# A change to a kernel

A Trainium2 kernel in raw Bass for eight cores. Each change is traced through the code before it is run; then its result is given, and at the end why.

## The inputs

From the reference program:

~~~python
kernel_name = 'mk_macaron_d2_jaxref_r8_9ea596'
~~~

The reference program's inputs, by name, type and shape, before any split over the cores:

~~~text
L0_attn_x: float32 [32, 256, 128]
L0_attn_w_qkv: float32 [384, 128]
L0_attn_w_proj: float32 [128, 128]
L0_attn_b_proj: float32 [128]
L0_ffn_W_r: float32 [128, 128]
L0_ffn_W_k: float32 [128, 128]
L0_ffn_W_v: float32 [128, 128]
L0_ffn_mu_r: float32 [128]
L0_ffn_mu_k: float32 [128]
L1_attn_W_qkv: float32 [128, 3072]
L1_attn_b_qkv: float32 [3072]
L1_attn_W_out: float32 [1024, 128]
L1_attn_b_out: float32 [128]
L1_ffn_weight: float32 [128, 128]
L1_ffn_alpha: float32 [1]
L1_ffn_bias: float32 [128]
~~~

## The kernel

This version passes the check below. Parts that the changes do not touch are left out, as marked.

~~~python
from contextlib import ExitStack
import numpy as np
import concourse.bass as bass
import concourse.mybir as mybir
from concourse.bass_utils import run_bass_kernel_spmd
F32 = mybir.dt.float32
F32R = mybir.dt.float32r
ALU = mybir.AluOpType
ACT = mybir.ActivationFunctionType
AX_X = mybir.AxisListType.X
CORES = 8
BATCH, S, C = 32, 256, 128
NB = BATCH // CORES
P = 128
J = S // P
H, D = 16, 64
# ... lines 17 to 31 left out
NEVER = 1e6
DVE_PIECES = (0, 1, 3, 4, 5)
NORM, UPDATE = "dve", "dve"
WARM_GAP, WARM_SHARE = 0.374, 0.02
# ... lines 36 to 43 stand in the diff
        eng.wait_ge(sem, value)
class Pair:
    def __init__(self, n):
        self.n = n
        self.b, self.pr = divmod(n, PAIRS)
        self.slot = n % 2
        self.at = n % SLOTS
# ... lines 51 to 55 left out
def macaron_kernel(nc, x_in, w_qkv0, w_proj0, b_proj0, W_r, W_k, W_v, mu_r, mu_k,
                   W_qkv1, b_qkv1, W_out1, b_out1, w_tern, alpha, bias_tern, pos_t, x_out):
    ctx = ExitStack()
    with ctx:
        def sb(name, shape, dt=F32):
            return ctx.enter_context(nc.sbuf_tensor(name, shape, dt))
        def sem(name):
            return ctx.enter_context(nc.semaphore(name))
        def sems(prefix, names):
            return {n: sem(f"{prefix}_{n}") for n in names.split()}
        x = sb("x", [P, NB, J, C])
        ident, ones = sb("ident", [P, P]), sb("ones", [P, P])
# ... lines 68 to 72 left out
        FR, FK, FV, WQ, WK, WV, WP, TW = range(8)
# ... lines 74 to 92 left out
        nmax0, den0, rden0 = (sb(n, [P, NB, J]) for n in ("nmax0", "den0", "rden0"))
        wqk_hi, wqk_lo = sb("wqk_hi", [P, 2, HD], F32R), sb("wqk_lo", [P, 2, HD], F32R)
        wvo_hi, wvo_lo = sb("wvo_hi", [P, H, C], F32R), sb("wvo_lo", [P, H, C], F32R)
        wout = sb("wout", [P, PAIRS, C])
        bqkv = sb("bqkv", [P, 3, PAIRS])
# ... lines 98 to 112 stand in the diff
        w1_raw = sb("w1_raw", [P, 3 * HD])
        p1 = w1_raw[:, 0:4 * J * S].rearrange("p (s h c q) -> p s h c q", s=2, h=2, c=J)
        banks = [ctx.enter_context(nc.psum_tensor(f"bank{i}", [P, 512], F32)) for i in range(8)]
        def halves(b, w=C):
            return banks[b][:, 0:J * w].rearrange("p (j c) -> p j c", j=J)
        def two(ap):
            return ap.rearrange("p (j c) -> p j c", j=J)
        def in_order(ap):
            return ap.rearrange("c (p j) -> c j p", j=J)
        u = sems("setup", "consts_ready ident_zeroed x_loaded0 x_loaded ffn_w_loaded attn0_w_loaded tern_w_loaded "
# ... lines 123 to 129 stand in the diff
        N_CONSTS = 4
        MU_BANK, FR_BANK, FKV_BANK, ATTN0_BANK, TERN_BANK, BQKV_BANK = 2, 6, 3, 3, 3, 3
        def setup_sync(sp):
            sp.dma_start(x_flat[:, 0, :], xin_v[:, 0, :]).then_inc(u["x_loaded0"], 16)
            for k, w in ((FR, W_r), (FV, W_v)):
                sp.dma_start(w_raw[:, k, :], w).then_inc(u["ffn_w_loaded"], 16)
            sp.dma_start(x_flat[:, 1:NB, :], xin_v[:, 1:NB, :]).then_inc(u["x_loaded"], 16)
            sp.dma_start(w_raw[:, WQ:WV + 1, :], w_qkv0.rearrange("(k p) c -> p k c", p=P)
                         ).then_inc(u["attn0_w_loaded"], 16)
            sp.dma_start(w_raw[:, WP, :], w_proj0).then_inc(u["attn0_w_loaded"], 16)
            sp.dma_start(w_raw[:, TW, :], w_tern).then_inc(u["tern_w_loaded"], 16)
            sp.dma_start(alpha_b[:, :], alpha.rearrange("(o c) -> o c", o=1).to_broadcast([P, 1])
                         ).then_inc(u["tern_w_loaded"], 16)
            for row, b in ((bproj_b, b_proj0), (btern_b, bias_tern), (bout_b, b_out1)):
                sp.dma_start(row[:, :], b.rearrange("(o c) -> o c", o=1).to_broadcast([P, C])
                             ).then_inc(u["bias_loaded"], 16)
            sp.dma_start(bqkv_rows[:, :], b_qkv1.rearrange("(r c) -> r c", c=P)).then_inc(u["attn1_b_loaded"], 16)
            for half in range(2):
# ... lines 148 to 158 stand in the diff
            act.dma_start(w_raw[:, FK, :], W_k).then_inc(u["ffn_w_loaded"], 16)
        def setup_pool(pool):
            pool.memset(ident[:, :], 0.0).then_inc(u["ident_zeroed"], 1)
            pool.wait_ge(u["ident_zeroed"], 1)
            pool.affine_select(out=ident[:, :], in_=ident[:, :], compare_op=ALU.not_equal, fill=1.0, base=0,
                               pattern=[[-1, P]], channel_multiplier=1).then_inc(u["consts_ready"], 1)
            pool.memset(ones[:, :], 1.0).then_inc(u["consts_ready"], 1)
            pool.memset(minus_half[:, :], -0.5).then_inc(u["consts_ready"], 1)
# ... lines 167 to 173 stand in the diff
                pe.transpose(banks[MU_BANK][:, 0:P], ident[:, :], ident[:, :])
            pe.wait_ge(u["ffn_w_loaded"], 16 * 5)
            pe.transpose(banks[MU_BANK][:, 0:2], mu_rows[:, :], ident[0:2, 0:2]).then_inc(u["mu_ready"], 1)
            pe.transpose(banks[FR_BANK][:, 0:P], w_raw[:, FR, :], ident[:, :]).then_inc(u["ffn_wT_ready"], 1)
            for i, k in enumerate((FK, FV)):
                mm = pe.transpose(banks[FKV_BANK][:, i * P:(i + 1) * P], w_raw[:, k, :], ident[:, :])
# ... lines 180 to 190 stand in the diff
            dve.tensor_scalar(mu[:, 2:4], banks[MU_BANK][:, 0:2], -1.0, 1.0, ALU.mult, ALU.add).then_inc(u["mu_ready"], 1)
            dve.wait_ge(u["mu_ready"], 3)
            dve.wait_ge(u["ffn_wT_ready"], 1)
            for out, share in ((wT[:, FR, :], mu[:, 0:1]), (wr_prev[:, :], mu[:, 2:3])):
                dve.tensor_scalar(out, banks[FR_BANK][:, 0:P], share, None, ALU.mult).then_inc(u["ffn_w_ready"], 1)
        def setup_act(act):
            act.wait_ge(u["mu_ready"], 3)
            act.wait_ge(u["ffn_wT_ready"], 2)
            for out, share in ((wT[:, FK, :], mu[:, 1:2]), (wk_prev[:, :], mu[:, 3:4])):
                act.activation(out, banks[FKV_BANK][:, 0:P], ACT.Copy, scale=share).then_inc(u["ffn_w_ready"], 1)
            act.activation(wT[:, FV, :], banks[FKV_BANK][:, P:2 * P], ACT.Copy, scale=0.25).then_inc(u["ffn_w_ready"], 1)
        N_FFN_W = 5
        def attn0_w_pe(pe):
# ... lines 204 to 206 left out
            for i, k in enumerate((WV, WP)):
                mm = pe.transpose(banks[ATTN0_BANK][:, (i + 1) * P:(i + 2) * P], w_raw[:, k, :], ident[:, :])
            mm.then_inc(u["attn0_wT_ready"], 1)
# ... lines 210 to 214 left out
        def attn0_w_act(act):
            at = banks[ATTN0_BANK]
            act.wait_ge(u["attn0_wT_ready"], 1)
            act.activation(w_A[:, :], at[:, 0:P], ACT.Copy, scale=ATTN0_SCALE).then_inc(u["attn0_w_ready"], 1)
            act.copy(wT[:, WV:WP + 1, :].rearrange("p k c -> p (k c)"), at[:, P:3 * P]).then_inc(u["attn0_w_ready"], 1)
# ... lines 220 to 239 left out
        def tern_turn_pe(pe):
            pe.wait_ge(u["tern_chain"], 7)
            pe.transpose(banks[TERN_BANK][:, 0:P], tern_w[:, :], ident[:, :]).then_inc(u["tern_wT_ready"], 1)
        def tern_turned_act(act):
            act.wait_ge(u["tern_wT_ready"], 1)
            act.activation(wT[:, TW, :], banks[TERN_BANK][:, 0:P], ACT.Copy, scale=0.5).then_inc(u["tern_w_ready"], 1)
# ... lines 246 to 253 left out
        def w1_hi_act(i):
            def run(act):
                cols, (hi, _) = w1_piece(i)
                act.wait_ge(u["attn1_w_loaded"], 16)
                act.copy(hi, w1_raw[:, cols]).then_inc(u["w1_hi"], 1)
            return run
        def w1_lo(i):
            def run(eng):
                cols, (hi, lo) = w1_piece(i)
                eng.wait_ge(u["w1_hi"], i + 1)
                eng.tensor_tensor(lo, w1_raw[:, cols], hi.bitcast(F32), ALU.subtract).then_inc(u["w1_lo"], 1)
            return run
        VO_BANK, HALF_PAIRS = 3, PAIRS // 2
# ... lines 267 to 269 left out
        def vo_turn_pe(half):
            def run(pe):
# ... lines 272 to 276 left out
                for i in range(HALF_PAIRS):
                    at = 2 * HD + (half * HALF_PAIRS + i) * P
                    mm = pe.transpose(banks[VO_BANK][:, i * P:(i + 1) * P], w1_raw[:, at:at + P], ident[:, :])
                mm.then_inc(u["vo_turned"], 1)
# ... lines 281 to 287 left out
        def vo_pe(i):
            def run(pe):
# ... lines 290 to 295 left out
                for k in range(HALF_PAIRS):
                    mm = pe.matmul(banks[VO_BANK][:, k * P:(k + 1) * P], wvT[r, half * HALF_PAIRS + k, :],
                                   wout[r, half * HALF_PAIRS + k, :], start=True, stop=True)
                mm.then_inc(u["vo_ready"], 1)
# ... lines 300 to 313 left out
        def v_ones_pool(pool):
            pool.memset(v1[:, :, :, C:VW], 1.0).then_inc(u["v_ones"], 1)
        def bqkv_pe(pe):
            pe.wait_ge(u["tern_w_ready"], 1)
            pe.wait_ge(u["attn1_b_loaded"], 16 * 4)
            pe.transpose(banks[BQKV_BANK][:, 0:3 * PAIRS], bqkv_rows[:, :],
                         ident[0:3 * PAIRS, 0:3 * PAIRS]).then_inc(u["bqkv_T_ready"], 1)
# ... lines 321 to 324 left out
        def bv_rows_pe(pe):
            pe.wait_ge(u["bqk_ready"], 1)
            for i in range(PAIRS):
                mm = pe.matmul(banks[BQKV_BANK][:, P:2 * P], bqkv[:, 2, i:i + 1].to_broadcast([P, P]), wout[:, i, :],
                               start=(i == 0), stop=(i == PAIRS - 1))
            mm.then_inc(u["bv_rows_ready"], 1)
        def bout_dve(dve):
            dve.wait_ge(u["bias_loaded"], 16 * 3)
            dve.wait_ge(u["bv_rows_ready"], 1)
            dve.tensor_tensor(bout_b[:, :], bout_b[:, :], banks[BQKV_BANK][:, P:2 * P],
                              ALU.add).then_inc(u["bout_ready"], 1)
# ... lines 336 to 346 left out
        def ln_deviation(pool, q, s):
            pool.wait_ge(q["moments"], J * (s + 1))
            pool.tensor_scalar(var_eps[:, s, :], moments[:, s, :, 1], EPS, None, ALU.add).then_inc(q["var_ready"], 1)
# ... lines 350 to 356 left out
        def add_bias(pool, q, s, row):
            pool.tensor_tensor(x[:, s], x[:, s], row[:, :].unsqueeze(1).to_broadcast([P, J, C]),
                               ALU.add).then_inc(q["bias_added"], 1)
        def turn_tokens(pe, q, s, out):
            for j in range(J):
                pe.wait_ge(q["xn_ready"], J * s + j + 1)
                mm = pe.transpose(out[:, j, :], xn[:, s, j, :], ident[:, :])
# ... lines 364 to 374 left out
        def ffn_layer(at, q, before):
# ... lines 376 to 382 left out
            def pe(eng, step, s):
# ... lines 384 to 392 left out
                elif step == "gates":
                    if shared(s, at):
                        eng.wait_ge(q["relu_ready"], s + 1)
                    for j in range(J):
                        eng.matmul(two(bank_b(s, at))[:, j, :], xT[:, s, 1 + j::J], wT[:, FR, :], start=True, stop=False)
                        mm = eng.matmul(two(bank_b(s, at))[:, j, :], xT[:, s, j:S:J], wr_prev[:, :], start=False, stop=True)
                    mm.then_inc(q["r_ready"], 1)
                elif step == "values":
                    eng.wait_ge(q["kact_ready"], s + 1)
                    for j in range(J):
                        mm = eng.matmul(two(bank_a(s, at))[:, j, :], kact[:, s, j::J], wT[:, FV, :], start=True, stop=True)
# ... lines 404 to 453 left out
        def attn0_layer(at, q, before):
# ... lines 455 to 459 left out
            def pe(eng, step, s):
                A, B = CHAIN_BANKS[s][at]
# ... lines 462 to 464 left out
                elif step == "queries":
# ... lines 466 to 468 left out
                    eng.matmul(bank_b(s, at), w_A[:, :], xT[:, s, 1:1 + S], start=True, stop=True).then_inc(q["xA_ready"], 1)
                elif step == "values":
                    for c in range(J):
                        mm = eng.matmul(two(bank_a(s, at))[:, c, :], xT[:, s, 1 + c * P:1 + (c + 1) * P], wT[:, WV, :],
                                        start=True, stop=True)
                    mm.then_inc(q["v_ready"], 1)
                elif step == "scores":
# ... lines 476 to 478 left out
                    for j in range(J):
                        mm = eng.matmul(halves(B, S)[:, j, :], xA[:, s, j * P:(j + 1) * P], xT[:, s, 1:1 + S],
                                        start=True, stop=True)
                    mm.then_inc(q["s_ready"], 1)
                elif step == "mix":
# ... lines 484 to 486 left out
                    for j in range(J):
                        eng.wait_ge(q["share_ready"], J * s + j + 1)
                        for c in range(J):
                            mm = eng.matmul(halves(A, S)[:, c, j * P:(j + 1) * P],
                                            prob[:, s, j * S + c * P:j * S + (c + 1) * P],
                                            shares[:, s, j * C:(j + 1) * C], start=True, stop=True)
                    mm.then_inc(q["mix_ready"], 1)
                elif step == "weigh":
                    eng.wait_ge(q["mixed"], s + 1)
                    for c in range(J):
                        mm = eng.matmul(bank_b(s, at), v0[:, s, c * P:(c + 1) * P], mixed[:, s, c * S:(c + 1) * S],
                                        start=(c == 0), stop=(c == J - 1))
                    mm.then_inc(q["y_ready"], 1)
            def act(eng, step, s):
                A, B = CHAIN_BANKS[s][at]
                if step == "turned":
                    eng.wait_ge(q["t_ready"], s + 1)
                    eng.copy(in_order(xT[:, s, 1:1 + S]), two(bank_a(s, at))).then_inc(q["xT_ready"], 1)
                elif step == "queries":
# ... lines 506 to 508 left out
                    eng.copy(xA[:, s, :], bank_b(s, at)).then_inc(q["xA_copied"], 1)
                elif step == "values":
                    eng.wait_ge(q["v_ready"], s + 1)
                    eng.copy(v0[:, s, :], bank_a(s, at)).then_inc(q["v_copied"], 1)
                elif step in ("exp 0", "exp 1"):
                    j = int(step[-1])
                    eng.wait_ge(q["max_ready"], s + 1)
                    eng.activation(prob[:, s, j * S:(j + 1) * S], halves(B, S)[:, j, :], ACT.Exp,
                                   bias=nmax0[:, s, j:j + 1], accum_out=den0[:, s, j:j + 1]).then_inc(q["exp_ready"], 1)
                elif step == "mixed":
                    eng.wait_ge(q["mix_ready"], s + 1)
                    eng.copy(mixed[:, s, :], banks[A][:, :]).then_inc(q["mixed"], 1)
            def dve(eng, step, s):
# ... lines 522 to 539 left out
                elif step == "update":
                    eng.wait_ge(q["y_ready"], s + 1)
                    eng.wait_ge(q["bias_added"], s + 1)
                    eng.tensor_tensor(x_flat[:, s, :], x_flat[:, s, :], bank_b(s, at), ALU.add).then_inc(q["updated"], 1)
# ... lines 544 to 554 left out
        def turn_x(pe, s, out):
            for j in range(J):
                mm = pe.transpose(out[:, j, :], x[:, s, j, :], ident[:, :])
            return mm
        def tern_update(dve, q, s, y):
# ... lines 560 to 562 left out
            for j in range(J):
                dve.scalar_tensor_tensor(out=x[:, s, j, :], in0=y[:, j, :], scalar=rstd[:, s, j:j + 1],
                                         in1=x[:, s, j, :], op0=ALU.mult, op1=ALU.add).then_inc(q["updated"], 1)
        def tern_layer(at, q, before):
# ... lines 567 to 569 left out
            def pe(eng, step, s):
# ... lines 571 to 574 left out
                elif step == "project":
# ... lines 576 to 578 left out
                    for j in range(J):
                        mm = eng.matmul(two(bank_b(s, at))[:, j, :], xT[:, s, 1 + j * P:1 + (j + 1) * P], wT[:, TW, :],
                                        start=True, stop=True)
                    mm.then_inc(q["y_ready"], 1)
            def act(eng, step, s):
                eng.wait_ge(q["t_ready"], s + 1)
                eng.copy(xT[:, s, 1:1 + S], bank_a(s, at)).then_inc(q["xT_ready"], 1)
# ... lines 586 to 603 left out
        def split_layer(at, q, before):
# ... lines 605 to 608 left out
            def act(eng, step, s):
                eng.wait_ge(q["t_ready"], s + 1)
                eng.copy(x_hi[:, s, :], bank_a(s, at)).then_inc(q["x_hi_ready"], 1)
# ... lines 612 to 636 left out
        layer_sems = (f_a, a_b, f_c, t_d, s_e)
        layers = (ffn_layer(0, f_a, None), attn0_layer(1, a_b, f_a), ffn_layer(2, f_c, a_b), tern_layer(3, t_d, f_c),
                  split_layer(4, s_e, t_d))
# ... lines 640 to 646 stand in the diff
        Q_BANK, K_BANK, MAX_BANK, MISC, S_BANK = 0, 1, 2, 3, (4, 5)
        def apart(t):
            return t.n >= APART_FROM
# ... lines 650 to 668 left out
        def misc_before(t, place):
            at = [use[:2] for use in MISC_USES].index((t.pr, place)) + len(MISC_USES) * t.b
            for before in range(at - 1, -1, -1):
                b, k = divmod(before, len(MISC_USES))
                _, _, what, part, back = MISC_USES[k]
                if in_misc(what, b - back):
                    return what, part, b - back
# ... lines 676 to 690 stand in the diff
            if name in ("misc 0", "misc 1"):
                use = misc_use(t, int(name[-1]))
                if engine == "dve":
                    return bool(use) and use[0] == "tern project"
                return bool(use) and (engine == "pe" or use[0] != "tern project")
            if name in ("finish", "deviation", "bias"):
# ... lines 697 to 711 left out
        def done(engine, name, n):
            return part_end.get((engine, name, n), NEVER) + HOPS[engine] if n >= 0 else 0.0
# ... lines 714 to 738 left out
        def part_ready(engine, name, t):
# ... lines 740 to 770 left out
            if name == "maxima 0" and engine == "pe":
                return max(done("sp", "cross", n), done("sp", "place", n) + PLACED,
                           done("act", "turned maxima", n - 1))
            if name == "maxima 1" and engine == "pe":
                return done("dve", "maxima 0", n)
            if engine == "dve" and name[:6] == "maxima":
                return max(done("pe", name, n), done("pe", "turn maxima", n - 2))
# ... lines 778 to 789 stand in the diff
                           done("pe", "weigh odd" if name[-1] == "1" else "weigh even", n - 2))
            if name == "weigh even":
                free_at = done("dve", "even", n - 1) if n > APART_FROM else odd_done(n - 1)
                return max(done("act", "exp 0", n), free_at, ended.get((VO, VO_GROUPS), NEVER),
                           misc_done("act", ("values", J * (t.pr // PG) + J - 1, b)))
            if name == "weigh odd":
                free_at = odd_done(n - 1) if apart(t) else done("dve", "even", n)
# ... lines 797 to 805 left out
            if name == "divide odd":
                b_2, pr_2 = divmod(n - b - 2, PAIRS - 1)
                return max(done("dve", "odd", n), done("pool", "add odd", b_2 * PAIRS + pr_2))
            return done("act", "divide odd", n)
        ATTN0_W, TERN_W, SPLITS, BIASES, ZEROS, VO = range(NB, NB + 6)
        PARTS = [("pe", "maxima 0", "maxima 1", "turn maxima"), ("pe", "weigh even", "weigh odd"),
                 ("pe", "misc 0", "misc 1"), ("pe", "scores 0", "scores 1"), ("pe", "keys"), ("pe", "queries"),
                 ("act", "misc 0", "misc 1"), ("act", "divide odd"), ("act", "exp 0", "exp 1"), ("act", "turned maxima"),
                 ("act", "split queries"), ("act", "split keys"),
# ... lines 815 to 821 stand in the diff
        chain_plan.append([(0, *planned) for planned in (
            ("pe", attn0_w_pe, 0.45), ("act", attn0_w_act, 0.66))])
        chain_plan.append([(0, *planned) for planned in (
            ("dve", tern_abs_dve, 0.3), ("pe", tern_sum_pe, 0.11), ("dve", tern_w_dve, 2.0),
            ("pe", tern_turn_pe, 0.11), ("act", tern_turned_act, 0.3),
            ("pool", late_setup_pool, 0.6))])
        chain_plan.append([(i, *planned) for i in range(PIECES) for planned in (
            ("act", w1_hi_act(i), 0.59),
# ... lines 830 to 836 stand in the diff
                ("pe", vo_pe(i), 1.2), ("act", vo_hi_act(i), 0.59), ("dve", vo_lo_dve(i), 0.72))])
        for engine, *names in PARTS:
            chain_plan.append([(n, engine, name, part_us(engine, name, Pair(n))) for n in range(LAST_STEP + 1)
                               for name in names if has_part(engine, name, Pair(n))])
        END = len(layers) - 1
        after = {(0, 1, "queries"): [(ATTN0_W, 0)], (0, 3, "project"): [(TERN_W, 0)],
# ... lines 843 to 846 left out
        place, last = [0] * CHAINS, [None] * CHAINS
# ... lines 848 to 851 left out
        def could_begin(s):
# ... lines 853 to 859 left out
            if (s, layer, step) == (0, 0, "keys"):
                begin = max(begin, FIRST_WEIGHTS)
            for chain, at in after.get((s, layer, step), ()):
                begin = max(begin, ended.get((chain, at), NEVER) + HOPS["dve"])
            return begin
        IN_STEP = dict(pe=("maxima 0", "weigh odd", "misc 0", "maxima 1", "scores 0", "scores 1", "keys", "queries",
# ... lines 866 to 872 stand in the diff
                return RANK[s], s - LOOP
            return layer + STAGE.get(step, 0), IN_STEP[engine].index(step)
        while any(place[s] < len(chain_plan[s]) for s in range(CHAINS)):
            begins = {s: could_begin(s) for s in range(CHAINS) if place[s] < len(chain_plan[s])}
            soonest = min(begins, key=begins.get)
            engine = chain_plan[soonest][place[soonest]][1]
# ... lines 879 to 896 left out
        at, seen = 0.0, False
# ... lines 898 to 919 left out
        def wait_o_read(eng, t, par):
            if par == 0 or t.pr == PAIRS - 1:
                wait(eng, q["x_added"], (added(t.n) if par else added(t.n - 1) + J) if t.n >= 0 else 0)
            else:
                wait(eng, q["odd_divided"], J * (t.n - t.b) + J if t.n >= 0 else 0)
        def attn1_pe(eng):
            def project(t, z):
                if t.pr == 0:
                    eng.wait_ge(s_e["x_lo_ready"], t.b + 1)
                if t.n == 0:
                    eng.wait_ge(u["w1_lo"], PIECES)
                wait(eng, q["k_sum_ready"] if z else q["q_lo_ready"], t.n)
                cols = slice(t.pr * P, (t.pr + 1) * P)
                out = banks[K_BANK if z else Q_BANK][:, 0:S]
                eng.matmul(out, wqk_hi[:, z, cols], x_hi[:, t.b, :], start=True, stop=False)
                eng.matmul(out, wqk_hi[:, z, cols], x_lo[:, t.b, :], start=False, stop=False)
                eng.matmul(out, wqk_lo[:, z, cols], x_hi[:, t.b, :], start=False,
                           stop=True).then_inc(q["k_ready"] if z else q["q_ready"], 1)
# ... lines 938 to 949 stand in the diff
                    mm = eng.matmul(halves(MAX_BANK, S)[:, j, :], q_twice[:, par, t.at, j * P:(j + 1) * P],
                                    k_parts[:, par, t.at, :], start=True, stop=True)
# ... lines 952 to 965 stand in the diff
                    out = halves(S_BANK[par], S)[:, c, :]
                    eng.matmul(out, k_parts[:, par, t.at, keys], q_twice[:, par, t.at, :], start=True, stop=False)
                    mm = eng.matmul(out, k_ones[:, par, t.at, keys], q_rest[:, par, t.at, :], start=False, stop=True)
                mm.then_inc(q["scores_ready"], 1)
            def weigh(t, par):
                if t.n == 0 and par == 0:
                    eng.wait_ge(s_e["x_lo_ready"], 2)
                    eng.wait_ge(u["v_ones"], 1)
# ... lines 974 to 984 left out
                for j in range(J):
                    for c in range(J):
                        mm = eng.matmul(o_head(t, par)[:, j, :], p1[:, t.slot, par, c, j * P:(j + 1) * P],
                                        v1[:, c, 2 * t.pr + par, :], start=(c == 0), stop=(c == J - 1))
                mm.then_inc(q["pv_ready"], 1)
            def misc(t, place):
# ... lines 991 to 1014 left out
                elif what == "tern turn":
# ... lines 1016 to 1018 left out
                    for j in range(J):
                        eng.wait_ge(q["x_added"], added((b + 1) * PAIRS - 1) - (J - 1 - j))
                        mm = eng.transpose(halves(MISC)[:, j, :], x[:, b, j, :], ident[:, :])
                    mm.then_inc(t_f["t_ready"], 1)
                else:
                    eng.wait_ge(t_f["xT_ready"], b + 1)
                    for j in range(J):
                        mm = eng.matmul(halves(MISC)[:, j, :], xT[:, b, 1 + j * P:1 + (j + 1) * P], wT[:, TW, :],
                                        start=True, stop=True)
                    mm.then_inc(t_f["y_ready"], 1)
# ... lines 1029 to 1046 left out
        def wait_halves_placed(eng, t):
            if t.exists:
                eng.wait_ge(crossed[t.at], 32 * (t.n // SLOTS + 1))
                eng.wait_ge(placed[t.at], 32 * (t.n // SLOTS + 1))
        def attn1_act(eng):
            def exp(t, par):
                eng.wait_ge(q["scores_ready"], 2 * t.n + par + 1)
                wait(eng, q["pv_ready"], 2 * (t.n - 2) + par + 1)
                eng.activation(p1[:, t.slot, par, :, :], halves(S_BANK[par], S), ACT.Exp,
                               scale=ATTN1_SCALE).then_inc(q["exp_ready"], 1)
            def misc(t, place):
                what, part, b = misc_use(t, place)
                if what == "values":
                    g, j = divmod(part, J)
                    eng.wait_ge(q["v_ready"], b * VG + part + 1)
                    wait(eng, q["pv_ready"], (b - 1) * H + (g + 1) * HG)
                    eng.copy(v1[:, j, g * HG:(g + 1) * HG, 0:C],
                             banks[MISC][:, :].rearrange("p (h c) -> p h c", c=C)).then_inc(q["v_copied"], 1)
                else:
                    eng.wait_ge(t_f["t_ready"], b + 1)
                    eng.copy(xT[:, b, 1:1 + S], banks[MISC][:, 0:S]).then_inc(t_f["xT_ready"], 1)
            def divide_odd(t):
                eng.wait_ge(q["rden_ready"], 2 * (t.n + 1))
                k = t.n - t.b
                wait(eng, q["odd_added"], k - 1)
                for j in range(J):
                    eng.activation(o_odd[:, k % 2, j, :], o_head(t, 1)[:, j, 0:C], ACT.Copy,
                                   scale=rden1[:, t.slot, 1, j:j + 1]).then_inc(q["odd_divided"], 1)
# ... lines 1075 to 1082 stand in the diff
                    exp(t, int(name[-1]))
                elif name == "divide odd":
                    divide_odd(t)
                elif name == "split keys":
                    eng.wait_ge(q["k_sum_ready"], t.n + 1)
                    wait_halves_placed(eng, t.back(2))
                    eng.copy(k_hi[:, t.slot], k_sum[:, t.slot, :]).then_inc(q["k_hi_ready"], 1)
                elif name == "split queries":
# ... lines 1091 to 1094 left out
                    eng.activation(q_hi[:, t.slot], banks[Q_BANK][:, 0:S], ACT.Identity,
                                   bias=bqk[:, 0, t.pr:t.pr + 1]).then_inc(q["q_hi_ready"], 1)
            return part
        def attn1_dve(eng):
            def divide(t, par):
                start = added(t.n - 1) + J * par
                if par and on_dve(t, par):
                    eng.wait_ge(q["odd_added"], (PAIRS - 1) * (t.b + 1))
                    eng.wait_ge(q["x_added"], start)
                    eng.tensor_tensor(x[:, t.b], x[:, t.b], odd_sum[:, t.b % 2], ALU.add).then_inc(q["x_added"], 1)
                    start += 1
                eng.wait_ge(q["pv_ready"], 2 * t.n + par + 1)
                if par:
                    wait(eng, q["odd_divided"], J * (t.n - t.b - 1))
                eng.reciprocal(rden1[:, t.slot, par, :], o_head(t, par)[:, :, C]).then_inc(q["rden_ready"], 1)
# ... lines 1110 to 1112 left out
                wait(eng, q["x_added"], start)
                for j in range(J):
                    eng.scalar_tensor_tensor(out=x[:, t.b, j, :], in0=o_head(t, par)[:, j, 0:C],
                                             scalar=rden1[:, t.slot, par, j:j + 1], in1=x[:, t.b, j, :],
                                             op0=ALU.mult, op1=ALU.add).then_inc(q["x_added"], 1)
            def finish(b):
                for j in range(J):
                    eng.wait_ge(q["x_added"], added((b + 1) * PAIRS - 1) - (J - 1 - j))
                    eng.bn_stats(stats[:, b, j, :], x[:, b, j, :]).then_inc(t_f["stats"], 1)
                ln_moments(eng, t_f, b)
# ... lines 1123 to 1129 stand in the diff
                    reduce(t, int(name[-1]))
                elif name == "rest of queries":
                    eng.wait_ge(q["q_hi_ready"], t.n + 1)
                    eng.scalar_tensor_tensor(out=q_lo[:, t.slot], in0=banks[Q_BANK][:, 0:S],
                                             scalar=bqk[:, 0, t.pr:t.pr + 1], in1=q_hi[:, t.slot].bitcast(F32),
                                             op0=ALU.add, op1=ALU.subtract).then_inc(q["q_lo_ready"], 1)
                elif name == "misc 0":
                    tern_update(eng, t_f, t.b - 1, halves(MISC))
                elif name == "sums":
# ... lines 1139 to 1142 left out
                    wait(eng, q["k_lo_ready"], t.n - 1)
                    wait(eng, q["k_hi_ready"], t.n - 1)
                    eng.scalar_tensor_tensor(out=k_sum[:, t.slot, :], in0=banks[K_BANK][:, 0:S],
                                             scalar=bqk[:, 1, t.pr:t.pr + 1], in1=pos[:, :], op0=ALU.add,
                                             op1=ALU.add).then_inc(q["k_sum_ready"], 1)
# ... lines 1148 to 1156 left out
        def attn1_pool(eng):
            def part(name, t):
# ... lines 1159 to 1163 left out
                elif name == "add odd":
                    k = t.n - t.b
                    eng.wait_ge(q["odd_divided"], J * (k + 1))
                    if t.pr == 0:
                        eng.wait_ge(u["bout_ready"], 1)
                        wait(eng, q["x_added"], added((t.b - 1) * PAIRS - 1) if t.b > 1 else 0)
                    else:
                        eng.wait_ge(q["odd_added"], k)
                    eng.tensor_tensor(odd_sum[:, t.b % 2], o_odd[:, k % 2],
                                      odd_sum[:, t.b % 2] if t.pr else bout_b[:, :].unsqueeze(1).to_broadcast([P, J, C]),
                                      ALU.add).then_inc(q["odd_added"], 1)
# ... lines 1175 to 1181 left out
                    eng.wait_ge(t_f["bias_added"], t.b)
            return part
        def attn1_sync(eng):
# ... lines 1185 to 1215 stand in the diff
                    eng.dma_start(xout_v[:, b, :], x_flat[:, b, :]).then_inc(stored, 16)
            return part
        block = ctx.enter_context(nc.Block())
        @block.sync
        def _(sp):
            setup_sync(sp)
            run_chains(sp, "sp", attn1_sync(sp))
            sp.wait_ge(stored, 16 * NB)
# ... lines 1224 to 1228 left out
        def _(pe):
            pe.wait_ge(u["consts_ready"], N_CONSTS)
# ... lines 1231 to 1252 left out
def build_program(arrays):
    nc = bass.Bass("TRN2", target_bir_lowering=False)
    args = [nc.dram_tensor(name, shape, dt, kind="ExternalInput").ap() for name, shape, dt in arrays]
    args.append(nc.dram_tensor("out", (NB, S, C), F32, kind="ExternalOutput").ap())
# ... lines 1257 to 1266 left out
~~~

## The check

Each version is built for the chip and then run in the instruction-level simulator with its race detector on. The run must end, and the outputs must be finite and agree with the reference within bounds. A version can fail by a data race, a semaphore race, a deadlock, NaN or inf, wrong values, a read of memory that it has not written, or a refusal by the build. The simulator fills memory that was never written with NaN and refuses most reads of bytes that still belong to an earlier tile.

## Change 1, to the kernel above

~~~diff
--- before.py
+++ after.py
@@ -36,8 +36,10 @@
 AWAY = 1
 SIDE = True
 SLOTS = 4
+M_ROWS = 66
+M_ROW = (64, 0)
 PLACED = 0.249
-STAGES = (0.0, 0.65, 0.96, 1.15, -0.39, 0.38, 1.99, 0.63, 0.96, 2.78, 3.0, 1.96, 2.1, 2.65, 4.88, 5.0, 5.32, 5.8, 5.0, 6.0, 5.92, 5.84, 6.55, 6.74)
+STAGES = (0.0, 0.65, 0.96, 1.15, -0.39, 0.38, 1.99, 0.63, 0.96, 2.78, 3.0, 1.96, 2.1, 4.88, 5.0, 5.32, 5.8, 5.0, 6.0, 5.92, 5.84, 6.55, 6.74)
 APART_FROM = 8
 def wait(eng, sem, value):
     if value > 0:
@@ -98,15 +100,15 @@
         bqk = bqkv[:, 0:2]
         pos = sb("pos", [P, S])
         x_hi, x_lo = sb("x_hi", [P, NB, S], F32R), sb("x_lo", [P, NB, S], F32R)
-        qk_parts = sb("qk_parts", [P, 2, 4, SLOTS, S], F32R)
-        q_twice, k_ones = qk_parts[:, :, 0], qk_parts[:, :, 1]
-        k_parts, q_rest = qk_parts[:, :, 2], qk_parts[:, :, 3]
+        qk_parts = sb("qk_parts", [P, 2, SLOTS, 4, S], F32R)
+        q_twice, k_ones = qk_parts[:, :, :, 0], qk_parts[:, :, :, 1]
+        k_parts, q_rest = qk_parts[:, :, :, 2], qk_parts[:, :, :, 3]
         halves_of = sb("halves_of", [P, 2, 4, S], F32R)
         q_hi, k_hi, k_lo, q_lo = (halves_of[:, :, i] for i in range(4))
         k_sum = sb("k_sum", [P, 2, S])
         v1 = sb("v1", [P, J, H, VW])
-        nm1 = sb("nm1", [P, 2, 2 * J])
-        m_rows = sb("m_rows", [2 * J, 2, P], F32R)
+        nm1 = sb("nm1", [P, 2, J, M_ROWS], F32R)
+        ident_r = sb("ident_r", [P, P], F32R)
         wvT = v1[:, 0, 0:PAIRS, 0:C]
         rden1 = sb("rden1", [P, 2, 2, J])
         o_odd, odd_sum = sb("o_odd", [P, 2, J, C]), sb("odd_sum", [P, 2, J, C])
@@ -123,7 +125,7 @@
                           "bias_loaded attn1_w_loaded attn1_b_loaded mu_ready ffn_wT_ready ffn_w_ready "
                           "attn0_wT_ready attn0_w_ready tern_abs tern_sum tern_chain tern_wT_ready tern_w_ready "
                           "vo_turned vo_T vo_ready vo_hi vo_lo btern_ready bqkv_T_ready bqk_ready bv_rows_ready bout_ready "
-                          "w1_hi w1_lo attn1_zeroed ones_rows v_ones")
+                          "w1_hi w1_lo attn1_zeroed ident_rounded k_zeroed v_ones")
         xin_v = x_in.rearrange("b (p j) c -> p b (j c)", j=J)
         xout_v = x_out.rearrange("b (p j) c -> p b (j c)", j=J)
         x_flat = x[:, :, :, :].rearrange("p b j c -> p b (j c)")
@@ -148,11 +150,6 @@
                 sp.dma_start(pos[half * D:(half + 1) * D, :], pos_t).then_inc(u["attn1_b_loaded"], 16)
             sp.dma_start(wout[:, :, :], W_out1.rearrange("(i p) e -> p i e", p=P)).then_inc(u["attn1_b_loaded"], 16)
             sp.dma_start(w1_raw[:, :], W_qkv1[:, :]).then_inc(u["attn1_w_loaded"], 16)
-            sp.wait_ge(u["attn1_zeroed"], 4)
-            sp.wait_ge(u["consts_ready"], N_CONSTS)
-            for par, row in ((0, D), (1, 0)):
-                sp.dma_start(k_ones[row:row + 1, par].bitcast(F32).rearrange("o i (h c) -> o (i h) c", c=P),
-                             ones[0:SLOTS * J, :]).then_inc(u["ones_rows"], 16)
         def setup_act_loads(act):
             for row, m in ((0, mu_r), (1, mu_k)):
                 act.dma_start(mu_rows[row:row + 1, :], m.rearrange("(o c) -> o c", o=1)).then_inc(u["ffn_w_loaded"], 16)
@@ -167,7 +164,11 @@
             pool.memset(xT[:, :, 0:1], 0.0).then_inc(u["consts_ready"], 1)
         def zeros_pool(par):
             def run(pool):
-                pool.memset(k_ones[:, par].bitcast(F32), 0.0).then_inc(u["attn1_zeroed"], 1)
+                pool.memset(k_ones[:, par].bitcast(F32), 0.0).then_inc(u["k_zeroed"], 1)
+                pool.wait_ge(u["k_zeroed"], 2 * par + 1)
+                row = M_ROW[par]
+                pool.memset(k_ones[row:row + 1, par].bitcast(F32), 1.0).then_inc(u["k_zeroed"], 1)
+                pool.wait_ge(u["k_zeroed"], 2 * par + 2)
             return run
         def setup_pe(pe):
             for _ in range(WARM_UP):
@@ -180,11 +181,13 @@
             mm.then_inc(u["ffn_wT_ready"], 1)
         def zeros_dve(dve):
             dve.memset(q_rest[:, 0].bitcast(F32), 0.0).then_inc(u["attn1_zeroed"], 1)
+            dve.memset(nm1[:, :, :, :].bitcast(F32), 0.0).then_inc(u["attn1_zeroed"], 1)
         def zeros_act(act):
             act.wait_ge(u["consts_ready"], N_CONSTS)
-            act.activation(q_rest[:, 1].rearrange("p i (h c) -> p (i h) c", c=P),
-                           ones[:, :].unsqueeze(1).to_broadcast([P, SLOTS * J, P]), ACT.Copy,
+            act.activation(q_rest[:, 1].rearrange("p i (h c) -> p i h c", c=P),
+                           ones[:, :].unsqueeze(1).unsqueeze(1).to_broadcast([P, SLOTS, J, P]), ACT.Copy,
                            scale=0.0).then_inc(u["attn1_zeroed"], 1)
+            act.copy(ident_r[:, :], ident[:, :]).then_inc(u["ident_rounded"], 1)
         def setup_dve(dve):
             dve.wait_ge(u["mu_ready"], 1)
             dve.tensor_copy(mu[:, 0:2], banks[MU_BANK][:, 0:2]).then_inc(u["mu_ready"], 1)
@@ -640,7 +643,6 @@
         q = sems("b", "k_ready q_ready q_hi_ready q_lo_ready k_sum_ready k_hi_ready k_lo_ready v_ready v_copied "
                       "max_scored max_ready mT_ready mT_copied scores_ready exp_ready pv_ready rden_ready x_added "
                       "odd_divided odd_added")
-        m_placed = [sem(f"b_m_placed{i}") for i in range(2)]
         crossed = [sem(f"b_crossed{i}") for i in range(SLOTS)]
         placed = [sem(f"b_placed{i}") for i in range(SLOTS)]
         stored = sem("x_stored")
@@ -676,15 +678,15 @@
             return None
         STAGE = dict(zip(("keys", "queries", "sums", "split keys", "split queries", "rest of keys",
                           "rest of queries", "cross", "place", "maxima 0", "maxima 1", "turn maxima", "turned maxima",
-                          "place maxima", "scores 0", "scores 1", "exp 0", "exp 1", "weigh even",
+                          "scores 0", "scores 1", "exp 0", "exp 1", "weigh even",
                           "weigh odd", "even", "odd", "divide odd", "add odd"), STAGES))
         PART_US = {("pe", "maxima"): 0.236, ("pe", "weigh"): 0.9, ("pe", "scores"): 0.475, ("pe", "keys"): 0.354,
-                   ("pe", "queries"): 0.354, ("pe", "turn"): 0.11,
-                   ("act", "exp"): 0.59, ("act", "turned"): 0.27, ("act", "split"): 0.45, ("act", "misc"): 0.59,
+                   ("pe", "queries"): 0.354, ("pe", "turn"): 0.13,
+                   ("act", "exp"): 0.59, ("act", "turned"): 0.8, ("act", "split"): 0.45, ("act", "misc"): 0.59,
                    ("dve", "rest"): 0.48, ("dve", "maxima"): 0.69, ("dve", "even"): 0.9, ("dve", "odd"): 0.15, ("act", "divide"): 0.6, ("pool", "add"): 0.75,
                    ("dve", "finish"): 0.91, ("dve", "sums"): 0.48,
                    ("dve", "tern"): 0.7,
-                   ("pool", "rest"): 0.75, ("pool", "deviation"): 1.05, ("pool", "bias"): 0.75, ("sp", "place"): 1.0, ("sp", "cross"): 1.0,
+                   ("pool", "rest"): 0.75, ("pool", "deviation"): 1.05, ("pool", "bias"): 0.75, ("sp", "place"): 1.3, ("sp", "cross"): 1.36,
                    ("sp", "store"): 0.5}
         MISC_US = {"values": 0.71, "tern turn": 0.25, "tern project": 0.45}
         def has_part(engine, name, t):
@@ -778,12 +780,10 @@
             if name == "turn maxima":
                 return done("dve", "maxima 1", n)
             if name == "turned maxima":
-                return max(done("pe", "turn maxima", n), done("sp", "place maxima", n - 2))
-            if name == "place maxima":
-                return done("act", "turned maxima", n)
+                return max(done("pe", "turn maxima", n), done("pe", "scores 1", n - SLOTS))
             if name[:6] == "scores":
                 first = [] if n else [ended.get((1, END), NEVER) + HOPS["dve"], ended.get((3, AWAY - 1), NEVER) + HOPS["dve"]]
-                return max([done("sp", "place maxima", n),
+                return max([done("act", "turned maxima", n),
                             done("act", "exp" + name[6:], n - 1)] + first)
             if name[:3] == "exp":
                 return max(done("pe", "scores" + name[3:], n),
@@ -815,7 +815,7 @@
                  ("dve", "rest of queries"), ("dve", "maxima 0", "maxima 1"), ("dve", "even", "odd"),
                  ("dve", "misc 0", "finish"), ("dve", "sums"),
                  ("pool", "rest of keys"), ("pool", "add odd"), ("pool", "bias", "deviation"),
-                 ("sp", "cross"), ("sp", "place"), ("sp", "place maxima"), ("sp", "store")]
+                 ("sp", "cross"), ("sp", "place"), ("sp", "store")]
         LOOP = NB + 6
         CHAINS = LOOP + len(PARTS)
         chain_plan = [[(at, *planned) for at, layer in enumerate(layers) for planned in layer["plan"][s]] for s in range(NB)]
@@ -830,7 +830,7 @@
             ("dve", w1_lo(i), 0.75, SIDE) if i in DVE_PIECES else ("pool", w1_lo(i), 1.3, SIDE))])
         chain_plan.append([(0, *planned) for planned in (
             ("pe", bqkv_pe, 0.1), ("act", bqkv_act, 0.2), ("pe", bv_rows_pe, 1.8), ("dve", bout_dve, 0.3))])
-        chain_plan.append([(par, "pool", zeros_pool(par), 1.8) for par in range(2)] + [(2, "pool", v_ones_pool, 0.3)])
+        chain_plan.append([(par, "pool", zeros_pool(par), 2.6) for par in range(2)] + [(2, "pool", v_ones_pool, 0.3)])
         chain_plan.append([(0, *planned) for half in range(2) for planned in (
             ("pe", vo_turn_pe(half), 0.45), ("act", vo_turned_act(half), 0.59))] + [
             (1 + i, *planned) for i in range(VO_GROUPS) for planned in (
@@ -866,7 +866,7 @@
                            "turn maxima", "misc 1", "weigh even"),
                        act=("misc 0", "exp 0", "exp 1", "divide odd", "turned maxima", "split queries", "misc 1", "split keys"),
                        dve=("rest of queries", "maxima 0", "maxima 1", "even", "odd", "misc 0", "finish", "sums"),
-                       pool=("rest of keys", "add odd", "bias", "deviation"), sp=("place maxima", "cross", "place", "store"))
+                       pool=("rest of keys", "add odd", "bias", "deviation"), sp=("cross", "place", "store"))
         def order(s):
             layer, engine, step = chain_plan[s][place[s]][:3]
             if s < LOOP:
@@ -938,12 +938,12 @@
             def row_max(t, par):
                 if t.n == 0 and par == 0:
                     eng.wait_ge(u["mu_ready"], 3)
-                    eng.wait_ge(u["attn1_zeroed"], 4)
-                    eng.wait_ge(u["ones_rows"], 16 * 2)
+                    eng.wait_ge(u["attn1_zeroed"], 3)
+                    eng.wait_ge(u["k_zeroed"], 4)
                 if par == 0:
                     eng.wait_ge(crossed[t.at], 32 * (t.n // SLOTS + 1))
                     eng.wait_ge(placed[t.at], 32 * (t.n // SLOTS + 1))
-                    wait(eng, q["mT_copied"], t.n)
+                    wait(eng, q["mT_copied"], 2 * t.n)
                 else:
                     eng.wait_ge(q["max_ready"], 2 * t.n + 1)
                 for j in range(J):
@@ -952,14 +952,18 @@
                 mm.then_inc(q["max_scored"], 1)
             def turn_maxima(t):
                 eng.wait_ge(q["max_ready"], 2 * (t.n + 1))
-                eng.transpose(banks[MAX_BANK][0:2 * J, 0:P], nm1[:, t.slot, :], ident[:, :]).then_inc(q["mT_ready"], 1)
+                if t.n == 0:
+                    eng.wait_ge(u["ident_rounded"], 1)
+                for j in range(J):
+                    mm = eng.matmul(banks[MAX_BANK][0:M_ROWS, j * P:(j + 1) * P], nm1[:, t.slot, j, :], ident_r[:, :],
+                                    start=True, stop=True)
+                mm.then_inc(q["mT_ready"], 1)
             def scores(t, par):
                 if t.n == 0 and par == 0:
                     eng.wait_ge(s_e["x_lo_ready"], 2)
                 elif t.n == 0:
                     eng.wait_ge(layer_sems[AWAY - 1]["updated"], NB)
-                if par == 0:
-                    eng.wait_ge(m_placed[t.slot], 32 * (t.n // 2 + 1))
+                eng.wait_ge(q["mT_copied"], 2 * t.n + par + 1)
                 wait(eng, q["exp_ready"], 2 * t.n + par - 1)
                 for c in range(J):
                     keys = slice(c * P, (c + 1) * P)
@@ -1075,8 +1079,10 @@
             def part(name, t):
                 if name == "turned maxima":
                     eng.wait_ge(q["mT_ready"], t.n + 1)
-                    wait(eng, m_placed[t.slot], 32 * (t.n // 2))
-                    eng.copy(m_rows[:, t.slot, :], banks[MAX_BANK][0:2 * J, 0:P]).then_inc(q["mT_copied"], 1)
+                    wait(eng, q["scores_ready"], 2 * (t.n - SLOTS + 1))
+                    for par, row in enumerate(M_ROW):
+                        eng.copy(q_rest[row:row + 1, par, t.at, :],
+                                 banks[MAX_BANK][row:row + 1, 0:S]).then_inc(q["mT_copied"], 1)
                 elif name in ("misc 0", "misc 1"):
                     misc(t, int(name[-1]))
                 elif name in ("exp 0", "exp 1"):
@@ -1123,7 +1129,7 @@
             def reduce(t, par):
                 eng.wait_ge(q["max_scored"], 2 * t.n + par + 1)
                 wait(eng, q["mT_ready"], t.n - 1)
-                eng.tensor_reduce(nm1[:, t.slot, par * J:(par + 1) * J], halves(MAX_BANK, S), AX_X, ALU.max,
+                eng.tensor_reduce(nm1[:, t.slot, :, M_ROW[par]], halves(MAX_BANK, S), AX_X, ALU.max,
                                   negate=True).then_inc(q["max_ready"], 1)
             def part(name, t):
                 if name in ("maxima 0", "maxima 1"):
@@ -1185,31 +1191,26 @@
             def part(name, t):
                 if name == "cross":
                     if t.n == 0:
-                        eng.wait_ge(u["attn1_zeroed"], 4)
+                        eng.wait_ge(u["attn1_zeroed"], 3)
+                        eng.wait_ge(u["k_zeroed"], 4)
                     eng.wait_ge(q["q_hi_ready"], t.n + 1)
                     eng.wait_ge(q["k_hi_ready"], t.n + 1)
                     wait(eng, q["scores_ready"], 2 * (t.n - SLOTS + 1))
                     for par in range(2):
                         r, o = HALF[par], HALF[1 - par]
-                        eng.dma_start(qk_parts[o, par, 0:3:2, t.at, :].bitcast(F32),
+                        eng.dma_start(qk_parts[o, par, t.at, 0:3:2, :].bitcast(F32),
                                       halves_of[r, t.slot, 0:2, :].bitcast(F32)).then_inc(crossed[t.at], 16)
                 elif name == "place":
                     eng.wait_ge(q["q_lo_ready"], t.n + 1)
                     eng.wait_ge(q["k_lo_ready"], t.n + 1)
                     if t.n == 0:
-                        eng.wait_ge(u["attn1_zeroed"], 4)
+                        eng.wait_ge(u["attn1_zeroed"], 3)
+                        eng.wait_ge(u["k_zeroed"], 4)
                     wait(eng, q["scores_ready"], 2 * (t.n - SLOTS + 1))
                     for par in range(2):
                         r = HALF[par]
-                        eng.dma_start(qk_parts[r, par, :, t.at, :].bitcast(F32),
-                                      halves_of[r, t.slot, :, :].bitcast(F32)).then_inc(placed[t.at], 16)
-                elif name == "place maxima":
-                    eng.wait_ge(q["mT_copied"], t.n + 1)
-                    for par, row in ((0, D), (1, 0)):
-                        eng.dma_start(q_rest[row:row + 1, par, t.at, :].bitcast(F32)
-                                      .rearrange("o (j p) -> o j p", j=J),
-                                      m_rows[par * J:(par + 1) * J, t.slot, :].bitcast(F32)
-                                      ).then_inc(m_placed[t.slot], 16)
+                        eng.dma_start(qk_parts[r, par, t.at].rearrange("p i c -> p (i c)").bitcast(F32),
+                                      halves_of[r, t.slot].rearrange("p i c -> p (i c)").bitcast(F32)).then_inc(placed[t.at], 16)
                 elif name == "store":
                     b = t.b - 1
                     eng.wait_ge(t_f["updated"], J * (b + 1))
~~~

### Trace

1. Hunks in order.
- Constants: `M_ROWS = 66`, `M_ROW = (64, 0)`, one entry dropped from `STAGES`.
- `qk_parts` becomes [P, 2, SLOTS, 4, S] with its four views. `nm1` becomes [P, 2, J, 66] F32R, `m_rows` goes, and `ident_r` is new.
- Semaphores: `ones_rows` goes; `ident_rounded` and `k_zeroed` come.
- `setup_sync` loses two waits and the two DMAs of ones rows.
- `zeros_pool` writes zeros, then a row of ones. `zeros_dve` adds a memset of `nm1`. `zeros_act` has a new pattern and a copy to `ident_r`.
- `m_placed` goes. The planner's names and conditions lose "place maxima", and some of its costs change.
- `row_max`, `turn_maxima`, `scores`, ACT's "turned maxima", DVE's `reduce`, and SP's "cross" and "place" change.

2. Planner tables. The new name list runs from "keys" to "add odd" and has 23 entries; `STAGES` after the change also has 23, and the dropped value 2.65 stood at the 14th place, that of "place maxima". The `PARTS` and `IN_STEP` entries for "sp" lose the name together. Other uses could only be in left-out lines.

3. The layout. `qk_parts[:, :, :, 0]` is [P, 2, SLOTS, S], so `q_twice[:, par, t.at, ...]` keeps its indices. "place" takes `qk_parts[r, par, t.at]`, [64, 4, 256], contiguous, flattened to [64, 1024]. The source `halves_of[r, t.slot]` is also [64, 1024] in the order q_hi, k_hi, k_lo, q_lo. The destination order is q_twice, k_ones, k_parts, q_rest, the same pairing as before. "cross" writes parts 0 and 2 from `halves_of[r, t.slot, 0:2, :]`, so both sides are [64, 2, 256]. Partitions are stepped only by dim 0.

4. Do the ones survive? The old code put them in row D = 64 for par 0 and row 0 for par 1. `M_ROW` holds the same pair. "place" writes `k_ones` only in `HALF[par]`; the `HALF` definition is left out, but the old rows needed the opposite half too. "cross" skips parts 1 and 3, so the ones row and the maxima row are untouched.

5. Zeros on Pool. par 0: the memset raises `k_zeroed` to 1, `wait_ge(..., 1)`, the row memset raises it to 2, `wait_ge(..., 2)`. par 1 gives 3 and 4. The overlapping second write therefore waits for the first across the Q7 cores, which program order alone would not give. One engine owns every increment, so no wait has two possible sources.

6. Is `attn1_zeroed` 3 the full count? The increments are DVE's `q_rest[:, 0]`, DVE's `nm1`, and ACT's `q_rest[:, 1]`: three. Pool's two former ones moved to `k_zeroed`, final value 4. PE's first `row_max`, SP's first "cross" and SP's first "place" each wait for 3 and 4. Later SP parts follow these on the same queue, after its waits.

7. Removed waits on SP: `attn1_zeroed` 4 and `consts_ready`. They guarded the ones DMAs, and the first uses now carry their own waits. PE's wait on `ones_rows` went with its producer.

8. `zeros_act`: the output `q_rest[:, 1]` has a slot step of 1024 elements and is viewed [P, 4, 2, 128]. The input is ones [P, 1, 1, 128] broadcast to [P, 4, 2, 128]. Shapes agree, and three free dims fit the 4-D operand layout. The slot and half dims could no longer be merged, which explains the new form. `ident_r` is copied after `consts_ready`, and PE waits on `ident_rounded` at t.n = 0.

9. The turned maxima. `reduce` writes `nm1[:, slot, :, M_ROW[par]]`, [P, 2] with step 66, from `halves(MAX_BANK, S)` reduced along X: [P, 2]. Then for each j, PE multiplies stationary [128, 66] by moving [128, 128], giving partitions 0..65, columns 128j..128j+127. Row 64 column 128j + p is par 0's negated max for query 128j + p; row 0 holds par 1's. That is the query order of `q_rest` columns. Columns 1..63 and 65 of `nm1` were zeroed, so no NaN enters the stationary operand.

10. PSUM flags. The second `start=True` clears bank 2's written bits but not data, and no group accumulates afterwards. Column block 0 stays readable. The 66 partitions and 256 columns fit one bank.

11. Could DVE's `nm1` memset land over a reduce? The reduce waits on `max_scored`, incremented by PE after `attn1_zeroed` 3. The slot reuse at t.n = 2 waits on `mT_ready` 1, that is turn 0 finished; at t.n = 31 it waits on 30, turn 29, same slot.

12. ACT's copies. For par 0 the source is bank 2 row 64 and the destination `q_rest[64:65, 0, t.at]`; for par 1, row 0 to row 0. Each reads and writes the same partition at a quadrant start, 256 fp32 each, with an F32R output to SBUF. The zero fills of those bytes precede PE's first maxima, hence `mT_ready` 1, hence ACT. "place" DMAs for the slot write other partitions.

13. Slot reuse of `q_rest`. t.n = 4 waits on `scores_ready` 2·(4−4+1) = 2, both heads of step 0; t.n = 31 waits on 56, both heads of step 27. t.n = 3 asks 0, slot untouched before. The increment sits on the last matmul of `scores`, and matmuls finish in order.

14. `mT_copied` now rises by two per step. `scores(t, 0)` waits on 2n+1, the row-64 copy, which enumerates first and belongs to par 0; `scores(t, 1)` waits on 2n+2. `row_max(t, 0)` waits on 2n, both copies of step n−1, before overwriting bank 2. At n = 1 that is 2; at n = 31 it is 62. Apart from the reuse of `m_rows`, which is gone too, old `m_placed` ordered nothing else: `crossed` and `placed` are awaited by PE in `row_max` of the same step.

15. Does PE write bank 2 while DVE reads? `turn_maxima` waits on `max_ready` 2(n+1), both reduces done. `row_max(t, 1)` waits on 2n+1. ACT reads only after `mT_ready`. No pair of engines meets in the bank.

16. A cycle? ACT step n needs PE's turn n and scores n−4; PE's scores n needs ACT's copies n. The planner mirrors both: `done("pe", "scores 1", n - SLOTS)` and `done("act", "turned maxima", n)`. Emission order therefore respects the waits. Pool's own waits refer to instructions just issued.

17. Numerics and legality. The maximum is rounded to F32R in `nm1`; one shift is added to every key of a query, and numerator and denominator use the same exp values, so rounding cancels. Both matmul operands are F32R. The remaining doubt is a `tensor_reduce` with F32R output: it is a max, no accumulation in narrow form, and F32R is 4 bytes. The Trainium skill does not say whether the builder objects.

18. Space: `nm1` grows from 32 to 1056 bytes, `ident_r` adds 512, `m_rows` frees 1024. Net growth is about 0.5 KiB; the total cannot be formed from the printed lines.

19. Weighing: no fault was followed to a failure. The riskiest access is ACT's direct write into `q_rest`, closed by `wait(eng, q["scores_ready"], 2 * (t.n - SLOTS + 1))` together with PE's `wait_ge(q["mT_copied"], 2 * t.n + par + 1)`. The lesser risk is a builder refusal of the F32R reduce. The forecast is a pass.

Verdict before the run: it passes the check (chance of passing: 85 in 100).

### Result

The version passed the check.

## Why change 1 passed

A near version failed with a data race:

~~~text
RaceCondition: Serialization hazard (Pool instruction with Q7 core 0 writing SBUF partitions 64-79 then Pool instruction with Q7 core 4 writing SBUF partitions 64-79): the earlier instruction is Pool instruction #13 and engine Pool is only synchronized with Pool instructions through #12 when the current instruction issues; two Q7 cores both reading, or both writing, the same 16 SBUF partitions at the same time can corrupt data and hang the Pool engine (seen on trn2 hardware). Make the Pool engine wait for the earlier instruction's completion before it issues the current one.
Earlier instruction:
[cut]
~~~

From that version to this one:

~~~diff
--- before.py
+++ after.py
@@ -166,7 +166,8 @@
             def run(pool):
                 pool.memset(k_ones[:, par].bitcast(F32), 0.0).then_inc(u["k_zeroed"], 1)
-                pool.wait_ge(u["k_zeroed"], par + 1)
+                pool.wait_ge(u["k_zeroed"], 2 * par + 1)
                 row = M_ROW[par]
-                pool.memset(k_ones[row:row + 1, par].bitcast(F32), 1.0).then_inc(u["attn1_zeroed"], 1)
+                pool.memset(k_ones[row:row + 1, par].bitcast(F32), 1.0).then_inc(u["k_zeroed"], 1)
+                pool.wait_ge(u["k_zeroed"], 2 * par + 2)
             return run
         def setup_pe(pe):
@@ -938,5 +939,6 @@
                 if t.n == 0 and par == 0:
                     eng.wait_ge(u["mu_ready"], 3)
-                    eng.wait_ge(u["attn1_zeroed"], 5)
+                    eng.wait_ge(u["attn1_zeroed"], 3)
+                    eng.wait_ge(u["k_zeroed"], 4)
                 if par == 0:
                     eng.wait_ge(crossed[t.at], 32 * (t.n // SLOTS + 1))
@@ -1190,5 +1192,6 @@
                 if name == "cross":
                     if t.n == 0:
-                        eng.wait_ge(u["attn1_zeroed"], 5)
+                        eng.wait_ge(u["attn1_zeroed"], 3)
+                        eng.wait_ge(u["k_zeroed"], 4)
                     eng.wait_ge(q["q_hi_ready"], t.n + 1)
                     eng.wait_ge(q["k_hi_ready"], t.n + 1)
@@ -1202,5 +1205,6 @@
                     eng.wait_ge(q["k_lo_ready"], t.n + 1)
                     if t.n == 0:
-                        eng.wait_ge(u["attn1_zeroed"], 5)
+                        eng.wait_ge(u["attn1_zeroed"], 3)
+                        eng.wait_ge(u["k_zeroed"], 4)
                     wait(eng, q["scores_ready"], 2 * (t.n - SLOTS + 1))
                     for par in range(2):
~~~

The place most easily broken is `zeros_pool`. Its row memset for par 0 starts at `M_ROW[0]` = 64. Q7 cores are counted from the operand's start partition, so core 0 serves partitions 64-79 there. In a full-height memset core 4 serves them. The Trainium skill's GPSIMD page says that consecutive Pool instructions are not a barrier between cores. The message supplies the rule that decides the case: two cores writing the same 16 partitions need a completion wait between the instructions, even where the bytes differ.

Two waits close this. `pool.wait_ge(u["k_zeroed"], 2 * par + 1)` separates the full memset from the row memset. `pool.wait_ge(u["k_zeroed"], 2 * par + 2)` separates the row memset from whatever Pool issues next.

The near version had only the first kind, `par + 1`, and its row memset incremented `attn1_zeroed`, on which Pool did not wait. Its message fits: core 0 wrote 64-79 first, then core 4, with Pool synchronized only through #12. Instruction #13 is likely par 0's row memset, and #12 the full memset before it. The later instruction is not named in what is printed. Readers kept complete counts when the increments moved: `attn1_zeroed` 3 and `k_zeroed` 4.

On a chip. No chip run of this version is shown, and a pass in the simulator leaves that open.

The trace in hindsight. The forecast was right. Step 5 decided it: it counted `k_zeroed` through 1, 2, 3 and 4 and saw that the Q7 cores need the wait between the overlapping memsets. It listed the trailing wait but did not say what it guards, namely core 0 on partitions 64-79 against core 4 in the next full-height write. Step 19 named ACT's write into `q_rest` as the riskiest access; the near run points to Pool's row memset. The result settles, for this check, the doubts about the F32R reduce (step 17) and space (step 18). Steps 4 and 12 rested partly on the left-out `HALF`.

To carry over. When a Pool write starting at a partition other than 0 is added, map its Q7 cores from that start and check for a completion wait both before it and before the next Pool instruction on those partitions, even where the bytes do not overlap.
